# A change to a kernel

A Trainium2 kernel in Tile for eight cores. Each change is traced through the code before it is run; then its result is given, and at the end why.

## The inputs

From the reference program:

~~~python
kernel_name = 'mk_flamingo_gated_d1_seqx_r8_244991'
~~~

The reference program's inputs, by name, type and shape, before any split over the cores:

~~~text
x: bfloat16 [2, 512, 128]
ctx_768: bfloat16 [2, 154, 96]
g_xattn: bfloat16 [1]
g_ffn: bfloat16 [1]
L0_xattn_Wq: bfloat16 [128, 128]
L0_xattn_bq: bfloat16 [128]
L0_xattn_Wk: bfloat16 [96, 128]
L0_xattn_bk: bfloat16 [128]
L0_xattn_Wv: bfloat16 [96, 128]
L0_xattn_bv: bfloat16 [128]
L0_xattn_Wo: bfloat16 [128, 128]
L0_xattn_bo: bfloat16 [128]
L0_ffn_gate_w: bfloat16 [128, 8]
L0_ffn_w1: bfloat16 [8, 128, 512]
L0_ffn_b1: bfloat16 [8, 512]
L0_ffn_w2: bfloat16 [8, 512, 128]
L0_ffn_b2: bfloat16 [8, 128]
~~~

## The kernel

This version passes the check below.

~~~python
import numpy as np
import ml_dtypes
from concourse import mybir
BF = mybir.dt.bfloat16
F16 = mybir.dt.float16
F32 = mybir.dt.float32
AF = mybir.ActivationFunctionType
OP = mybir.AluOpType
AX = mybir.AxisListType
def input_shard_spec():
    return {
        "x": ("core_a", ("core_b", "hbm"), None),
        "ctx_768": ("core_a", None, None),
    }
def _consts():
    c = np.zeros((128, 404), np.float32)
    c[:, 0:128] = np.eye(128)
    c[:, 128:256] = np.eye(128) - 1.0 / 128
    p = np.arange(128)
    for j in range(4):
        c[:, 256 + j] = ((p // 8) % 4) == j
    for h in range(16):
        c[:, 260 + h] = (p // 8) == h
    c[:, 276:404] = 1.0
    return c.astype(ml_dtypes.bfloat16)
def kernel(tc, ins, outs):
    nc = tc.nc
    out = outs[0]
    pe, dve, act, pool = nc.tensor, nc.vector, nc.scalar, nc.gpsimd
    const_d = nc.inline_tensor(_consts(), name="const_pack")
    with tc.sbuf_pool(name="sb", bufs=1) as sb, tc.psum_pool(name="ps", bufs=1) as ps:
        def S(shape, dt, name):
            return sb.tile(shape, dt, name=name)
        def P(shape, dt, name, bank):
            return ps.tile(shape, dt, name=name, offset=bank * 2048)
        cst = S([128, 404], BF, "cst")
        x_s = S([128, 128], BF, "x_s")
        c_s = S([128, 96], BF, "c_s")
        c_r = S([32, 96], BF, "c_r")
        wk = S([97, 128], BF, "wk")
        wv = S([97, 128], BF, "wv")
        wq = S([128, 128], BF, "wq")
        wo = S([128, 128], BF, "wo")
        bq = S([128, 1], BF, "bq")
        bo = S([128, 1], BF, "bo")
        gw = S([128, 8], BF, "gw")
        g2 = S([128, 2], BF, "g2")
        w1 = S([128, 8, 512], BF, "w1")
        w2 = S([128, 8, 4, 128], BF, "w2")
        b1z = S([128, 512], BF, "b1z")
        b2z = S([128, 128], BF, "b2z")
        ctx = ins["ctx_768"]
        nc.sync.dma_start(out=x_s[:], in_=ins["x"][0, :, :])
        nc.scalar.dma_start(out=cst[:], in_=const_d[:, :])
        nc.sync.dma_start(out=c_s[:], in_=ctx[0, 0:128, :])
        nc.scalar.dma_start(out=c_r[0:26, :], in_=ctx[0, 128:154, :])
        nc.sync.dma_start(out=wk[0:96, :], in_=ins["L0_xattn_Wk"][:, :])
        nc.scalar.dma_start(out=wq[:], in_=ins["L0_xattn_Wq"][:, :])
        nc.sync.dma_start(out=wk[96:97, :], in_=ins["L0_xattn_bk"][:].unsqueeze(0))
        nc.scalar.dma_start(out=bq[:], in_=ins["L0_xattn_bq"][:].unsqueeze(1))
        nc.sync.dma_start(out=wv[0:96, :], in_=ins["L0_xattn_Wv"][:, :])
        nc.scalar.dma_start(out=wo[:], in_=ins["L0_xattn_Wo"][:, :])
        nc.sync.dma_start(out=wv[96:97, :], in_=ins["L0_xattn_bv"][:].unsqueeze(0))
        act.preload_act_table_set("natural_log_exp_and_others")
        pool.memset(b1z[:], 0.0)
        pool.memset(b2z[:], 0.0)
        nc.gpsimd.dma_start(out=g2[:, 0:1], in_=ins["g_xattn"][:].unsqueeze(0).to_broadcast([128, 1]))
        nc.gpsimd.dma_start(out=g2[:, 1:2], in_=ins["g_ffn"][:].unsqueeze(0).to_broadcast([128, 1]))
        nc.gpsimd.dma_start(out=gw[:], in_=ins["L0_ffn_gate_w"][:, :])
        nc.gpsimd.dma_start(out=bo[:], in_=ins["L0_xattn_bo"][:].unsqueeze(1))
        w1_d = ins["L0_ffn_w1"].rearrange("e d h -> d e h")
        w2_d = ins["L0_ffn_w2"].rearrange("e (p c) d -> p e (c d)", c=4)
        for i in range(2):
            nc.sync.dma_start(out=w1[:, 4 * i : 4 * i + 4, :], in_=w1_d[:, 4 * i : 4 * i + 4, :])
        for i in range(2):
            nc.sync.dma_start(out=w2[:, 4 * i : 4 * i + 4, :, :].rearrange("p e c d -> p e (c d)"), in_=w2_d[:, 4 * i : 4 * i + 4, :])
        nc.gpsimd.dma_start(out=b1z[0:8, :], in_=ins["L0_ffn_b1"][:, :])
        nc.gpsimd.dma_start(out=b2z[0:8, :], in_=ins["L0_ffn_b2"][:, :])
        ident = cst[:, 0:128]
        cmat = cst[:, 128:256]
        ones = cst[:, 276:404]
        cT = S([97, 256], BF, "cT")
        dve.memset(cT[:], 0.0)
        dve.memset(cT[96:97, 0:128], 1.0)
        dve.memset(cT[96:97, 128:256].rearrange("p (g k) -> p g k", g=4)[:, :, 0:26], 1.0)
        Rl = S([128, 4, 128], F16, "Rl")
        pool.memset(Rl[:], 0.0)
        Vm = S([128, 4, 160], F16, "Vm")
        pool.memset(Vm[:], 0.0)
        Vr = S([128, 544], F16, "Vr")
        pool.memset(Vr[:], 0.0)
        OM = S([128, 160], F16, "OM")
        dve.memset(OM[:], 0.0)
        dve.memset(OM[:].rearrange("p (j f) -> p j f", f=40)[:, :, 0:8], 1.0)
        OR = S([128, 544], F16, "OR")
        dve.memset(OR[:], 0.0)
        for g in range(4):
            dve.memset(OR[32 * g : 32 * g + 26, :].rearrange("p (c f) -> p c f", f=136)[:, :, 32 * g : 32 * g + 8], 1.0)
        OH = S([128, 128], F16, "OH")
        pool.memset(OH[:], 0.0)
        p_xT = P([128, 128], BF, "p_xT", 0)
        pe.transpose(p_xT[:], x_s[:], ident)
        xT = S([128, 128], BF, "xT")
        dve.tensor_copy(xT[:], p_xT[:])
        st1 = S([128, 6], F32, "st1")
        ag1 = S([128, 2], F32, "ag1")
        dve.bn_stats(st1[:], x_s[:])
        dve.bn_aggr(ag1[:], st1[:])
        eps = S([128, 1], F32, "eps")
        pool.memset(eps[:], 1e-5)
        ln1 = S([128, 1], F32, "ln1")
        rs1 = S([128, 1], F32, "rs1")
        act.activation(ln1[:], ag1[:, 1:2], AF.Ln, bias=eps[:])
        act.activation(rs1[:], ln1[:], AF.Exp, scale=-0.5)
        p_W = P([128, 128], F32, "p_W", 5)
        pe.matmul(p_W[:], lhsT=cmat, rhs=wq[:])
        wqc = S([128, 128], F16, "wqc")
        act.activation(wqc[:], p_W[:], AF.Copy)
        p_XW = P([128, 128], F32, "p_XW", 3)
        pe.matmul(p_XW[:], lhsT=xT[:], rhs=wqc[:])
        XW = S([128, 128], F16, "XW")
        act.activation(XW[:], p_XW[:], AF.Copy)
        dg1 = S([128, 128], F16, "dg1")
        dve.tensor_scalar(dg1[:], ident, rs1[:], None, OP.mult)
        p_Q = P([128, 128], F32, "p_Q", 5)
        pe.matmul(p_Q[:], lhsT=XW[:], rhs=dg1[:])
        QT = S([128, 128], F16, "QT")
        dve.tensor_scalar(QT[:], p_Q[:], bq[:], None, OP.add)
        p_cT = P([96, 160], BF, "p_cT", 1)
        pe.transpose(p_cT[:, 0:128], c_s[:], ident)
        pe.transpose(p_cT[:, 128:154], c_r[0:26, :], cst[0:26, 0:26])
        act.activation(cT[0:96, 0:128], p_cT[:, 0:128], AF.Copy)
        dve.tensor_copy(
            cT[0:96, 128:256].rearrange("p (g k) -> p g k", g=4)[:, :, 0:26],
            p_cT[:, 128:154].unsqueeze(1).to_broadcast([96, 4, 26]),
        )
        p_K = P([128, 160], F32, "p_K", 2)
        pe.matmul(p_K[:], lhsT=wk[:], rhs=cT[:, 0:160])
        Km = S([128, 4, 160], F16, "Km")
        maskf = S([128, 4], F32, "maskf")
        pool.tensor_copy(maskf[:], cst[:, 256:260])
        for j in range(4):
            if j % 2 == 0:
                dve.tensor_scalar(Km[:, j, :], p_K[:], maskf[:, j : j + 1], None, OP.mult)
            else:
                act.activation(Km[:, j, :], p_K[:], AF.Copy, scale=maskf[:, j : j + 1])
        for g in range(4):
            s = slice(32 * g, 32 * g + 32)
            pool.tensor_copy(Rl[s, :, 32 * g : 32 * g + 32], Km[s, :, 128:160])
        p_V = P([128, 256], F32, "p_V", 4)
        pe.matmul(p_V[:, 0:128], lhsT=cT[:, 0:128], rhs=wv[:])
        pe.matmul(p_V[:, 128:256], lhsT=cT[:, 128:256], rhs=wv[:])
        dve.tensor_copy(
            Vm[:].rearrange("p q (j f) -> p q j f", f=40)[:, :, :, 0:8],
            p_V[:, 0:128].rearrange("p (q j d) -> p q j d", q=4, j=4),
        )
        for g in range(4):
            s = slice(32 * g, 32 * g + 32)
            o = Vr[s, :].rearrange("p (c f) -> p c f", f=136)[:, :, 32 * g : 32 * g + 8]
            i = p_V[s, 128 + 32 * g : 160 + 32 * g].rearrange("p (c d) -> p c d", c=4)
            dve.tensor_copy(o, i)
        ga = S([128, 2], F32, "ga")
        gsn = S([128, 2], F32, "gsn")
        gt = S([128, 2], F32, "gt")
        dve.scalar_tensor_tensor(ga[:], g2[:], -1.0, g2[:], OP.mult, OP.max)
        dve.tensor_scalar(gsn[:], g2[:], 0.0, 2.0, OP.is_ge, OP.mult)
        ge = S([128, 2], F32, "ge")
        act.activation(ge[:], ga[:], AF.Exp, scale=-2.0)
        gd = S([128, 2], F32, "gd")
        gr = S([128, 2], F32, "gr")
        gn = S([128, 2], F32, "gn")
        dve.tensor_scalar(gd[:], ge[:], 1.0, None, OP.add)
        dve.reciprocal(gr[:], gd[:])
        dve.tensor_scalar(gn[:], ge[:], -1.0, 1.0, OP.mult, OP.add)
        dve.scalar_tensor_tensor(gn[:], gsn[:], -1.0, gn[:], OP.add, OP.mult)
        dve.tensor_tensor(gt[:], gn[:], gr[:], OP.mult)
        M = S([128, 264], F16, "M")
        pool.tensor_copy(M[:, 0:128], cmat)
        pool.tensor_copy(M[:, 136:264], ident)
        p_g = P([128, 8], F32, "p_g", 7)
        pe.matmul(p_g[:], lhsT=cmat, rhs=gw[:])
        dve.tensor_copy(M[:, 128:136], p_g[:])
        p_oT = P([128, 128], BF, "p_oT", 6)
        pe.transpose(p_oT[:], wo[:], ident)
        woT = S([128, 128], BF, "woT")
        dve.tensor_copy(woT[:], p_oT[:])
        p_wm = P([128, 264], F32, "p_wm", 6)
        pe.matmul(p_wm[:], lhsT=woT[:], rhs=M[:])
        WoM = S([128, 264], F16, "WoM")
        dve.tensor_scalar(WoM[:], p_wm[:], gt[:, 0:1], None, OP.mult)
        p_bo = P([1, 264], F32, "p_bo", 7)
        pe.matmul(p_bo[:], lhsT=bo[:], rhs=M[:])
        boM = S([1, 264], F16, "boM")
        dve.tensor_scalar(boM[:], p_bo[:], gt[0:1, 0:1], None, OP.mult)
        p_S = P([128, 4, 512], F32, "p_S", 0)
        for j in range(4):
            for q in range(4):
                s = slice(32 * q, 32 * q + 32)
                pe.matmul(p_S[:, q, 128 * j : 128 * j + 128], lhsT=Km[s, j, 0:128], rhs=QT[s, :])
        p_R = P([128, 4, 128], F32, "p_R", 4)
        for c in range(4):
            pe.matmul(p_R[:, c, :], lhsT=Rl[:, c, :], rhs=QT[:])
        Pm = S([128, 4, 4, 128], BF, "Pm")
        Pr = S([128, 4, 128], BF, "Pr")
        p_O = P([128, 128], F32, "p_O", 5)
        p_Z = P([128, 128], F32, "p_Z", 7)
        sc = float(8 ** -0.5)
        for j in (0, 1, 4, 2, 3):
            if j < 4:
                act.activation(Pm[:, j, :, :], p_S[:, :, 128 * j : 128 * j + 128], AF.Exp, scale=sc)
                for q in range(4):
                    s = slice(32 * q, 32 * q + 32)
                    kw = dict(start=j == 0, stop=j == 3, skip_group_check=True)
                    pe.matmul(p_O[s, :], lhsT=Vm[:, q, 32 * j : 32 * j + 32], rhs=Pm[:, j, q, :], **kw)
                for q in range(4):
                    s = slice(32 * q, 32 * q + 32)
                    kw = dict(start=j == 0, stop=j == 3, skip_group_check=True)
                    pe.matmul(p_Z[s, :], lhsT=OM[:, 32 * j : 32 * j + 32], rhs=Pm[:, j, q, :], **kw)
            else:
                act.activation(Pr[:], p_R[:], AF.Exp, scale=sc)
                for c in range(4):
                    kw = dict(start=False, stop=False, skip_group_check=True)
                    pe.matmul(p_O[:], lhsT=Vr[:, 128 * c : 128 * c + 128], rhs=Pr[:, c, :], **kw)
                    pe.matmul(p_Z[:], lhsT=OR[:, 128 * c : 128 * c + 128], rhs=Pr[:, c, :], **kw)
        rZ = S([128, 128], F32, "rZ")
        oT = S([128, 128], F16, "oT")
        dve.reciprocal(rZ[:], p_Z[:])
        dve.tensor_tensor(oT[:], p_O[:], rZ[:], OP.mult)
        p_X = P([128, 264], F32, "p_X", 6)
        pe.matmul(p_X[:], lhsT=xT[:], rhs=M[:], start=True, stop=False)
        pe.matmul(p_X[:], lhsT=cst[0:1, 276:404], rhs=boM[:], start=False, stop=False)
        pe.matmul(p_X[:], lhsT=oT[:], rhs=WoM[:], start=False, stop=True)
        sq = S([128, 128], F32, "sq")
        ssq = S([128, 1], F32, "ssq")
        ln2 = S([128, 1], F32, "ln2")
        rs2 = S([128, 1], F32, "rs2")
        act.activation(sq[:], p_X[:, 0:128], AF.Square, accum_out=ssq[:])
        act.activation(ln2[:], ssq[:], AF.Ln, scale=1.0 / 128, bias=eps[:])
        act.activation(rs2[:], ln2[:], AF.Exp, scale=-0.5)
        act.preload_act_table_set("gelu_and_others")
        mx = S([128, 1], F32, "mx")
        dve.tensor_reduce(mx[:], p_X[:, 128:136], AX.X, OP.max)
        oh32 = S([128, 8], F32, "oh32")
        dve.tensor_scalar(oh32[:], p_X[:, 128:136], mx[:], None, OP.is_equal)
        dve.tensor_copy(OH[:, 0:8], oh32[:])
        dg = S([128, 8, 128], F16, "dg")
        for e in range(8):
            if e % 4 == 3:
                pool.tensor_scalar(dg[:, e, :], ident, oh32[:, e : e + 1], None, OP.mult)
            else:
                dve.tensor_scalar(dg[:, e, :], ident, oh32[:, e : e + 1], None, OP.mult)
        xn = S([128, 128], F16, "xn")
        dve.tensor_scalar(xn[:], p_X[:, 0:128], rs2[:], None, OP.mult)
        p_oh = P([128, 128], F32, "p_oh", 5)
        pe.matmul(p_oh[:], lhsT=OH[:], rhs=ident)
        ohT = S([128, 128], F16, "ohT")
        act.activation(ohT[:], p_oh[:], AF.Copy)
        xm = S([128, 8, 128], F16, "xm")
        for i in range(2):
            p_m = P([128, 4, 128], F32, f"p_m{i}", i)
            pe.matmul(p_m[:], lhsT=xn[:], rhs=dg[:, 4 * i : 4 * i + 4, :])
            if i == 0:
                dve.tensor_copy(xm[:, 0:4, :], p_m[:])
            else:
                act.activation(xm[:, 4:8, :], p_m[:], AF.Copy)
        hx = S([128, 1], F32, "hx")
        hr = S([128, 1], F32, "hr")
        dve.tensor_scalar(hr[:], rs2[:], 0.5, None, OP.mult)
        dve.scalar_tensor_tensor(hx[:], mx[:], -1.0, hr[:], OP.mult, OP.mult)
        th = S([128, 8], F32, "th")
        act.activation(th[:], p_X[:, 128:136], AF.Tanh, scale=hr[:], bias=hx[:])
        td = S([128, 8], F32, "td")
        tr = S([128, 8], F32, "tr")
        te = S([128, 8], F32, "te")
        ts = S([128, 1], F32, "ts")
        tw = S([128, 1], F32, "tw")
        Gs = S([128, 8], F32, "Gs")
        sg = S([128, 1], F32, "sg")
        dve.tensor_scalar(td[:], th[:], -1.0, 1.0, OP.mult, OP.add)
        dve.reciprocal(tr[:], td[:])
        dve.scalar_tensor_tensor(te[:], th[:], 1.0, tr[:], OP.add, OP.mult)
        dve.tensor_reduce(ts[:], te[:], AX.X, OP.add)
        dve.reciprocal(tw[:], ts[:])
        dve.tensor_tensor(sg[:], tw[:], gt[:, 1:2], OP.mult)
        dve.tensor_scalar(Gs[:], oh32[:], sg[:], None, OP.mult)
        x1 = S([128, 128], F32, "x1")
        act.activation(x1[:], p_X[:, 136:264], AF.Copy)
        h = S([128, 4, 128], BF, "h")
        b1v = b1z[:].rearrange("p (m c) -> p m c", c=4)
        for c in range(4):
            p_h = P([128, 128], F32, f"p_h{c}", 2 + (c % 2))
            pe.matmul(p_h[:], lhsT=b1v[:, :, c], rhs=ohT[:], start=True, stop=False)
            for e in range(8):
                w1v = w1[:, e, :].rearrange("p (m c) -> p m c", c=4)
                pe.matmul(p_h[:], lhsT=w1v[:, :, c], rhs=xm[:, e, :], start=False, stop=e == 7)
            act.activation(h[:, c, :], p_h[:], AF.Gelu)
        p_B = P([128, 128], F32, "p_B", 4)
        pe.matmul(p_B[:], lhsT=ohT[:], rhs=b2z[:])
        acc = S([128, 128], F32, "acc0")
        dve.scalar_tensor_tensor(acc[:], p_B[:], sg[:], x1[:], OP.mult, OP.add)
        mine = S([128, 128], BF, "mine")
        for e in range(8):
            p_Y = P([128, 128], F32, f"p_Y{e}", (0, 1, 5, 7)[e % 4])
            for c in range(4):
                pe.matmul(p_Y[:], lhsT=h[:, c, :], rhs=w2[:, e, c, :], start=c == 0, stop=c == 3)
            nacc = mine if e == 7 else S([128, 128], F32, f"acc{e + 1}")
            dve.scalar_tensor_tensor(nacc[:], p_Y[:], Gs[:, e : e + 1], acc[:], OP.mult, OP.add)
            acc = nacc
        every = S([128, 1024], BF, "every")
        with tc.collective(replica_groups=[list(range(8))], shared_outs=[every[:]], sems=1) as cc:
            (recv,) = cc.sems
            cc.remote_dma_broadcast_einops(every[:], mine[:], remote_sem=recv, repeat="R (p f) d -> S (R p) (f d)", sizes={"f": 8})
            cc.wait_inc(recv, 16, acquire=[every[:]])
        nc.sync.dma_start(out=out[:, :, :].flatten().rearrange("(p f) -> p f", p=128), in_=every[:])
~~~

## The check

Each version is built for the chip and then run in the instruction-level simulator with its race detector on. The run must end, and the outputs must be finite and agree with the reference within bounds. A version can fail by a data race, a semaphore race, a deadlock, NaN or inf, wrong values, a read of memory that it has not written, or a refusal by the build. The simulator fills memory that was never written with NaN and refuses most reads of bytes that still belong to an earlier tile. Tile gives a tile its slot at its first write; tiles of one tag take their slots in the order in which the code first writes them, while other ready work may be reordered; a deadlock over slots is found when the kernel is built.

## Change 1, to the kernel above

~~~diff
--- before.py
+++ after.py
@@ -1,9 +1,8 @@
-import numpy as np
-import ml_dtypes
 from concourse import mybir
 BF = mybir.dt.bfloat16
 F16 = mybir.dt.float16
 F32 = mybir.dt.float32
+I32 = mybir.dt.int32
 AF = mybir.ActivationFunctionType
 OP = mybir.AluOpType
 AX = mybir.AxisListType
@@ -12,31 +11,20 @@
         "x": ("core_a", ("core_b", "hbm"), None),
         "ctx_768": ("core_a", None, None),
     }
-def _consts():
-    c = np.zeros((128, 404), np.float32)
-    c[:, 0:128] = np.eye(128)
-    c[:, 128:256] = np.eye(128) - 1.0 / 128
-    p = np.arange(128)
-    for j in range(4):
-        c[:, 256 + j] = ((p // 8) % 4) == j
-    for h in range(16):
-        c[:, 260 + h] = (p // 8) == h
-    c[:, 276:404] = 1.0
-    return c.astype(ml_dtypes.bfloat16)
 def kernel(tc, ins, outs):
     nc = tc.nc
     out = outs[0]
     pe, dve, act, pool = nc.tensor, nc.vector, nc.scalar, nc.gpsimd
-    const_d = nc.inline_tensor(_consts(), name="const_pack")
     with tc.sbuf_pool(name="sb", bufs=1) as sb, tc.psum_pool(name="ps", bufs=1) as ps:
         def S(shape, dt, name):
             return sb.tile(shape, dt, name=name)
-        def P(shape, dt, name, bank):
-            return ps.tile(shape, dt, name=name, offset=bank * 2048)
-        cst = S([128, 404], BF, "cst")
+        def P(shape, dt, name, bank, off=0):
+            return ps.tile(shape, dt, name=name, offset=bank * 2048 + off)
+        ident = S([128, 128], BF, "ident")
+        onesb = S([128, 128], BF, "onesb")
+        cmat = S([128, 128], BF, "cmat")
         x_s = S([128, 128], BF, "x_s")
-        c_s = S([128, 96], BF, "c_s")
-        c_r = S([32, 96], BF, "c_r")
+        c_s = S([77, 192], BF, "c_s")
         wk = S([97, 128], BF, "wk")
         wv = S([97, 128], BF, "wv")
         wq = S([128, 128], BF, "wq")
@@ -49,46 +37,43 @@
         w2 = S([128, 8, 4, 128], BF, "w2")
         b1z = S([128, 512], BF, "b1z")
         b2z = S([128, 128], BF, "b2z")
-        ctx = ins["ctx_768"]
+        act.preload_act_table_set("natural_log_exp_and_others")
         nc.sync.dma_start(out=x_s[:], in_=ins["x"][0, :, :])
-        nc.scalar.dma_start(out=cst[:], in_=const_d[:, :])
-        nc.sync.dma_start(out=c_s[:], in_=ctx[0, 0:128, :])
-        nc.scalar.dma_start(out=c_r[0:26, :], in_=ctx[0, 128:154, :])
+        nc.sync.dma_start(out=wq[:], in_=ins["L0_xattn_Wq"][:, :])
+        nc.sync.dma_start(out=c_s[:], in_=ins["ctx_768"][0, :, :].rearrange("(p t) d -> p (t d)", t=2))
         nc.sync.dma_start(out=wk[0:96, :], in_=ins["L0_xattn_Wk"][:, :])
-        nc.scalar.dma_start(out=wq[:], in_=ins["L0_xattn_Wq"][:, :])
-        nc.sync.dma_start(out=wk[96:97, :], in_=ins["L0_xattn_bk"][:].unsqueeze(0))
-        nc.scalar.dma_start(out=bq[:], in_=ins["L0_xattn_bq"][:].unsqueeze(1))
         nc.sync.dma_start(out=wv[0:96, :], in_=ins["L0_xattn_Wv"][:, :])
-        nc.scalar.dma_start(out=wo[:], in_=ins["L0_xattn_Wo"][:, :])
-        nc.sync.dma_start(out=wv[96:97, :], in_=ins["L0_xattn_bv"][:].unsqueeze(0))
-        act.preload_act_table_set("natural_log_exp_and_others")
-        pool.memset(b1z[:], 0.0)
-        pool.memset(b2z[:], 0.0)
-        nc.gpsimd.dma_start(out=g2[:, 0:1], in_=ins["g_xattn"][:].unsqueeze(0).to_broadcast([128, 1]))
-        nc.gpsimd.dma_start(out=g2[:, 1:2], in_=ins["g_ffn"][:].unsqueeze(0).to_broadcast([128, 1]))
-        nc.gpsimd.dma_start(out=gw[:], in_=ins["L0_ffn_gate_w"][:, :])
-        nc.gpsimd.dma_start(out=bo[:], in_=ins["L0_xattn_bo"][:].unsqueeze(1))
+        nc.sync.dma_start(out=wo[:], in_=ins["L0_xattn_Wo"][:, :])
         w1_d = ins["L0_ffn_w1"].rearrange("e d h -> d e h")
         w2_d = ins["L0_ffn_w2"].rearrange("e (p c) d -> p e (c d)", c=4)
         for i in range(2):
             nc.sync.dma_start(out=w1[:, 4 * i : 4 * i + 4, :], in_=w1_d[:, 4 * i : 4 * i + 4, :])
-        for i in range(2):
             nc.sync.dma_start(out=w2[:, 4 * i : 4 * i + 4, :, :].rearrange("p e c d -> p e (c d)"), in_=w2_d[:, 4 * i : 4 * i + 4, :])
-        nc.gpsimd.dma_start(out=b1z[0:8, :], in_=ins["L0_ffn_b1"][:, :])
-        nc.gpsimd.dma_start(out=b2z[0:8, :], in_=ins["L0_ffn_b2"][:, :])
-        ident = cst[:, 0:128]
-        cmat = cst[:, 128:256]
-        ones = cst[:, 276:404]
+        pool.dma_start(out=wk[96:97, :], in_=ins["L0_xattn_bk"][:].unsqueeze(0))
+        pool.affine_select(ident[:], onesb[:], pattern=[[-1, 128]], compare_op=OP.is_equal, fill=0.0, base=0, channel_multiplier=1)
+        pool.dma_start(out=bq[:], in_=ins["L0_xattn_bq"][:].unsqueeze(1))
+        pool.dma_start(out=wv[96:97, :], in_=ins["L0_xattn_bv"][:].unsqueeze(0))
+        pool.dma_start(out=g2[:, 0:1], in_=ins["g_xattn"][:].unsqueeze(0).to_broadcast([128, 1]))
+        pool.dma_start(out=g2[:, 1:2], in_=ins["g_ffn"][:].unsqueeze(0).to_broadcast([128, 1]))
+        pool.dma_start(out=gw[:], in_=ins["L0_ffn_gate_w"][:, :])
+        pool.dma_start(out=bo[:], in_=ins["L0_xattn_bo"][:].unsqueeze(1))
+        pool.dma_start(out=b1z[0:8, :], in_=ins["L0_ffn_b1"][:, :])
+        pool.dma_start(out=b2z[0:8, :], in_=ins["L0_ffn_b2"][:, :])
+        dve.memset(onesb[:], 1.0)
+        negb = S([128, 128], BF, "negb")
+        dve.memset(negb[:], -1.0)
         cT = S([97, 256], BF, "cT")
         dve.memset(cT[:], 0.0)
         dve.memset(cT[96:97, 0:128], 1.0)
         dve.memset(cT[96:97, 128:256].rearrange("p (g k) -> p g k", g=4)[:, :, 0:26], 1.0)
-        Rl = S([128, 4, 128], F16, "Rl")
-        pool.memset(Rl[:], 0.0)
+        dve.memset(b1z[:], 0.0)
+        dve.memset(b2z[:], 0.0)
+        Krd = S([128, 128], F16, "Krd")
+        dve.memset(Krd[:], 0.0)
         Vm = S([128, 4, 160], F16, "Vm")
-        pool.memset(Vm[:], 0.0)
+        dve.memset(Vm[:], 0.0)
         Vr = S([128, 544], F16, "Vr")
-        pool.memset(Vr[:], 0.0)
+        dve.memset(Vr[:], 0.0)
         OM = S([128, 160], F16, "OM")
         dve.memset(OM[:], 0.0)
         dve.memset(OM[:].rearrange("p (j f) -> p j f", f=40)[:, :, 0:8], 1.0)
@@ -96,39 +81,60 @@
         dve.memset(OR[:], 0.0)
         for g in range(4):
             dve.memset(OR[32 * g : 32 * g + 26, :].rearrange("p (c f) -> p c f", f=136)[:, :, 32 * g : 32 * g + 8], 1.0)
-        OH = S([128, 128], F16, "OH")
-        pool.memset(OH[:], 0.0)
+        GsP = S([128, 128], F16, "GsP")
+        dve.memset(GsP[:], 0.0)
+        dve.tensor_scalar(cmat[:], ident[:], -1.0 / 128, None, OP.add)
+        mask = S([128, 4], F32, "mask")
+        dve.tensor_reduce(mask[:], ident[:].rearrange("p (q j d) -> p j q d", q=4, j=4), AX.XY, OP.add)
+        def newton_rsqrt(var, name):
+            v = S([128, 1], F32, name + "v")
+            h = S([128, 1], F32, name + "h")
+            s = S([128, 1], I32, name + "s")
+            dve.tensor_scalar(v[:], var, 1e-5, None, OP.add)
+            dve.tensor_scalar(h[:], v[:], -0.5, None, OP.mult)
+            dve.tensor_scalar(s[:], v[:].bitcast(I32), 1, None, OP.logical_shift_right)
+            yi = S([128, 1], I32, name + "yi")
+            dve.tensor_scalar(yi[:], s[:], -1.0, float(0x5F3759DF), OP.mult, OP.add)
+            y = yi[:].bitcast(F32)
+            for k in range(3):
+                a = S([128, 1], F32, f"{name}a{k}")
+                n = S([128, 1], F32, f"{name}y{k}")
+                dve.scalar_tensor_tensor(a[:], y, h[:], y, OP.mult, OP.mult)
+                dve.scalar_tensor_tensor(n[:], a[:], 1.5, y, OP.add, OP.mult)
+                y = n[:]
+            return y
         p_xT = P([128, 128], BF, "p_xT", 0)
-        pe.transpose(p_xT[:], x_s[:], ident)
+        pe.transpose(p_xT[:], x_s[:], ident[:])
         xT = S([128, 128], BF, "xT")
-        dve.tensor_copy(xT[:], p_xT[:])
+        act.activation(xT[:], p_xT[:], AF.Copy)
         st1 = S([128, 6], F32, "st1")
         ag1 = S([128, 2], F32, "ag1")
         dve.bn_stats(st1[:], x_s[:])
         dve.bn_aggr(ag1[:], st1[:])
-        eps = S([128, 1], F32, "eps")
-        pool.memset(eps[:], 1e-5)
-        ln1 = S([128, 1], F32, "ln1")
-        rs1 = S([128, 1], F32, "rs1")
-        act.activation(ln1[:], ag1[:, 1:2], AF.Ln, bias=eps[:])
-        act.activation(rs1[:], ln1[:], AF.Exp, scale=-0.5)
-        p_W = P([128, 128], F32, "p_W", 5)
-        pe.matmul(p_W[:], lhsT=cmat, rhs=wq[:])
-        wqc = S([128, 128], F16, "wqc")
-        act.activation(wqc[:], p_W[:], AF.Copy)
+        p_cs = P([128, 128], F32, "p_cs", 5)
+        pe.matmul(p_cs[:], lhsT=negb[:], rhs=wq[:])
+        ncs = S([128, 128], F32, "ncs")
+        act.activation(ncs[:], p_cs[:], AF.Copy)
         p_XW = P([128, 128], F32, "p_XW", 3)
-        pe.matmul(p_XW[:], lhsT=xT[:], rhs=wqc[:])
+        pe.matmul(p_XW[:], lhsT=xT[:], rhs=wq[:])
         XW = S([128, 128], F16, "XW")
-        act.activation(XW[:], p_XW[:], AF.Copy)
+        dve.scalar_tensor_tensor(XW[:], ncs[:], ag1[:, 0:1], p_XW[:], OP.mult, OP.add)
+        rs1 = newton_rsqrt(ag1[:, 1:2], "r1")
         dg1 = S([128, 128], F16, "dg1")
-        dve.tensor_scalar(dg1[:], ident, rs1[:], None, OP.mult)
+        dve.tensor_scalar(dg1[:], ident[:], rs1, None, OP.mult)
         p_Q = P([128, 128], F32, "p_Q", 5)
         pe.matmul(p_Q[:], lhsT=XW[:], rhs=dg1[:])
-        QT = S([128, 128], F16, "QT")
-        dve.tensor_scalar(QT[:], p_Q[:], bq[:], None, OP.add)
+        QT = S([128, 4, 128], F16, "QT")
+        bqm = S([128, 4], F32, "bqm")
+        dve.tensor_scalar(bqm[:], mask[:], bq[:], None, OP.mult)
+        for j in range(4):
+            if j % 2 == 0:
+                dve.tensor_scalar(QT[:, j, :], p_Q[:], mask[:, j : j + 1], bqm[:, j : j + 1], OP.mult, OP.add)
+            else:
+                act.activation(QT[:, j, :], p_Q[:], AF.Identity, bias=bqm[:, j : j + 1], scale=mask[:, j : j + 1])
         p_cT = P([96, 160], BF, "p_cT", 1)
-        pe.transpose(p_cT[:, 0:128], c_s[:], ident)
-        pe.transpose(p_cT[:, 128:154], c_r[0:26, :], cst[0:26, 0:26])
+        pe.transpose(p_cT[:, 0:77], c_s[:, 0:96], ident[0:77, 0:77])
+        pe.transpose(p_cT[:, 77:154], c_s[:, 96:192], ident[0:77, 0:77])
         act.activation(cT[0:96, 0:128], p_cT[:, 0:128], AF.Copy)
         dve.tensor_copy(
             cT[0:96, 128:256].rearrange("p (g k) -> p g k", g=4)[:, :, 0:26],
@@ -136,17 +142,11 @@
         )
         p_K = P([128, 160], F32, "p_K", 2)
         pe.matmul(p_K[:], lhsT=wk[:], rhs=cT[:, 0:160])
-        Km = S([128, 4, 160], F16, "Km")
-        maskf = S([128, 4], F32, "maskf")
-        pool.tensor_copy(maskf[:], cst[:, 256:260])
-        for j in range(4):
-            if j % 2 == 0:
-                dve.tensor_scalar(Km[:, j, :], p_K[:], maskf[:, j : j + 1], None, OP.mult)
-            else:
-                act.activation(Km[:, j, :], p_K[:], AF.Copy, scale=maskf[:, j : j + 1])
+        K = S([128, 128], F16, "K")
+        act.activation(K[:], p_K[:, 0:128], AF.Copy)
         for g in range(4):
             s = slice(32 * g, 32 * g + 32)
-            pool.tensor_copy(Rl[s, :, 32 * g : 32 * g + 32], Km[s, :, 128:160])
+            dve.tensor_copy(Krd[s, 32 * g : 32 * g + 32], p_K[s, 128:160])
         p_V = P([128, 256], F32, "p_V", 4)
         pe.matmul(p_V[:, 0:128], lhsT=cT[:, 0:128], rhs=wv[:])
         pe.matmul(p_V[:, 128:256], lhsT=cT[:, 128:256], rhs=wv[:])
@@ -159,6 +159,42 @@
             o = Vr[s, :].rearrange("p (c f) -> p c f", f=136)[:, :, 32 * g : 32 * g + 8]
             i = p_V[s, 128 + 32 * g : 160 + 32 * g].rearrange("p (c d) -> p c d", c=4)
             dve.tensor_copy(o, i)
+        p_S = P([128, 4, 512], F32, "p_S", 0)
+        for j in range(4):
+            for q in range(4):
+                s = slice(32 * q, 32 * q + 32)
+                pe.matmul(p_S[:, q, 128 * j : 128 * j + 128], lhsT=K[s, :], rhs=QT[s, j, :])
+        p_R = P([128, 4, 128], F32, "p_R", 4)
+        pe.matmul(p_R[:], lhsT=Krd[:], rhs=QT[:])
+        Pm = S([128, 4, 4, 128], BF, "Pm")
+        Pr = S([128, 4, 128], BF, "Pr")
+        p_O = P([128, 128], F32, "p_O", 5)
+        p_Z = P([128, 128], F32, "p_Z", 7)
+        sc = float(8 ** -0.5)
+        for j in (0, 1, 4, 2, 3):
+            if j < 4:
+                act.activation(Pm[:, j, :, :], p_S[:, :, 128 * j : 128 * j + 128], AF.Exp, scale=sc)
+                kw = dict(start=j == 0, stop=j == 3, skip_group_check=True)
+                for q in range(4):
+                    s = slice(32 * q, 32 * q + 32)
+                    pe.matmul(p_Z[s, :], lhsT=OM[:, 32 * j : 32 * j + 32], rhs=Pm[:, j, q, :], **kw)
+                for q in range(4):
+                    s = slice(32 * q, 32 * q + 32)
+                    pe.matmul(p_O[s, :], lhsT=Vm[:, q, 32 * j : 32 * j + 32], rhs=Pm[:, j, q, :], **kw)
+            else:
+                act.activation(Pr[:], p_R[:], AF.Exp, scale=sc)
+                kw = dict(start=False, stop=False, skip_group_check=True)
+                for c in range(4):
+                    pe.matmul(p_Z[:], lhsT=OR[:, 128 * c : 128 * c + 128], rhs=Pr[:, c, :], **kw)
+                    pe.matmul(p_O[:], lhsT=Vr[:, 128 * c : 128 * c + 128], rhs=Pr[:, c, :], **kw)
+        lnZ = S([128, 128], F32, "lnZ")
+        rZ = S([128, 128], F32, "rZ")
+        oT = S([128, 128], F16, "oT")
+        act.activation(lnZ[:], p_Z[:], AF.Ln)
+        last_exp = act.activation(rZ[:], lnZ[:], AF.Exp, scale=-1.0)
+        dve.tensor_tensor(oT[:], p_O[:], rZ[:], OP.mult)
+        with tc.issue_after(last_exp.ins):
+            act.preload_act_table_set("gelu_and_others")
         ga = S([128, 2], F32, "ga")
         gsn = S([128, 2], F32, "gsn")
         gt = S([128, 2], F32, "gt")
@@ -174,101 +210,50 @@
         dve.tensor_scalar(gn[:], ge[:], -1.0, 1.0, OP.mult, OP.add)
         dve.scalar_tensor_tensor(gn[:], gsn[:], -1.0, gn[:], OP.add, OP.mult)
         dve.tensor_tensor(gt[:], gn[:], gr[:], OP.mult)
-        M = S([128, 264], F16, "M")
-        pool.tensor_copy(M[:, 0:128], cmat)
-        pool.tensor_copy(M[:, 136:264], ident)
+        M = S([128, 136], F16, "M")
+        pool.tensor_copy(M[:, 8:136], ident[:])
         p_g = P([128, 8], F32, "p_g", 7)
-        pe.matmul(p_g[:], lhsT=cmat, rhs=gw[:])
-        dve.tensor_copy(M[:, 128:136], p_g[:])
+        pe.matmul(p_g[:], lhsT=cmat[:], rhs=gw[:])
+        dve.tensor_copy(M[:, 0:8], p_g[:])
         p_oT = P([128, 128], BF, "p_oT", 6)
-        pe.transpose(p_oT[:], wo[:], ident)
+        pe.transpose(p_oT[:], wo[:], ident[:])
         woT = S([128, 128], BF, "woT")
         dve.tensor_copy(woT[:], p_oT[:])
-        p_wm = P([128, 264], F32, "p_wm", 6)
+        p_wm = P([128, 136], F32, "p_wm", 6)
         pe.matmul(p_wm[:], lhsT=woT[:], rhs=M[:])
-        WoM = S([128, 264], F16, "WoM")
+        WoM = S([128, 136], F16, "WoM")
         dve.tensor_scalar(WoM[:], p_wm[:], gt[:, 0:1], None, OP.mult)
-        p_bo = P([1, 264], F32, "p_bo", 7)
+        p_bo = P([1, 136], F32, "p_bo", 7)
         pe.matmul(p_bo[:], lhsT=bo[:], rhs=M[:])
-        boM = S([1, 264], F16, "boM")
+        boM = S([1, 136], F16, "boM")
         dve.tensor_scalar(boM[:], p_bo[:], gt[0:1, 0:1], None, OP.mult)
-        p_S = P([128, 4, 512], F32, "p_S", 0)
-        for j in range(4):
-            for q in range(4):
-                s = slice(32 * q, 32 * q + 32)
-                pe.matmul(p_S[:, q, 128 * j : 128 * j + 128], lhsT=Km[s, j, 0:128], rhs=QT[s, :])
-        p_R = P([128, 4, 128], F32, "p_R", 4)
-        for c in range(4):
-            pe.matmul(p_R[:, c, :], lhsT=Rl[:, c, :], rhs=QT[:])
-        Pm = S([128, 4, 4, 128], BF, "Pm")
-        Pr = S([128, 4, 128], BF, "Pr")
-        p_O = P([128, 128], F32, "p_O", 5)
-        p_Z = P([128, 128], F32, "p_Z", 7)
-        sc = float(8 ** -0.5)
-        for j in (0, 1, 4, 2, 3):
-            if j < 4:
-                act.activation(Pm[:, j, :, :], p_S[:, :, 128 * j : 128 * j + 128], AF.Exp, scale=sc)
-                for q in range(4):
-                    s = slice(32 * q, 32 * q + 32)
-                    kw = dict(start=j == 0, stop=j == 3, skip_group_check=True)
-                    pe.matmul(p_O[s, :], lhsT=Vm[:, q, 32 * j : 32 * j + 32], rhs=Pm[:, j, q, :], **kw)
-                for q in range(4):
-                    s = slice(32 * q, 32 * q + 32)
-                    kw = dict(start=j == 0, stop=j == 3, skip_group_check=True)
-                    pe.matmul(p_Z[s, :], lhsT=OM[:, 32 * j : 32 * j + 32], rhs=Pm[:, j, q, :], **kw)
-            else:
-                act.activation(Pr[:], p_R[:], AF.Exp, scale=sc)
-                for c in range(4):
-                    kw = dict(start=False, stop=False, skip_group_check=True)
-                    pe.matmul(p_O[:], lhsT=Vr[:, 128 * c : 128 * c + 128], rhs=Pr[:, c, :], **kw)
-                    pe.matmul(p_Z[:], lhsT=OR[:, 128 * c : 128 * c + 128], rhs=Pr[:, c, :], **kw)
-        rZ = S([128, 128], F32, "rZ")
-        oT = S([128, 128], F16, "oT")
-        dve.reciprocal(rZ[:], p_Z[:])
-        dve.tensor_tensor(oT[:], p_O[:], rZ[:], OP.mult)
-        p_X = P([128, 264], F32, "p_X", 6)
+        p_X = P([128, 136], F32, "p_X", 6)
         pe.matmul(p_X[:], lhsT=xT[:], rhs=M[:], start=True, stop=False)
-        pe.matmul(p_X[:], lhsT=cst[0:1, 276:404], rhs=boM[:], start=False, stop=False)
+        pe.matmul(p_X[:], lhsT=onesb[0:1, :], rhs=boM[:], start=False, stop=False)
         pe.matmul(p_X[:], lhsT=oT[:], rhs=WoM[:], start=False, stop=True)
-        sq = S([128, 128], F32, "sq")
-        ssq = S([128, 1], F32, "ssq")
-        ln2 = S([128, 1], F32, "ln2")
-        rs2 = S([128, 1], F32, "rs2")
-        act.activation(sq[:], p_X[:, 0:128], AF.Square, accum_out=ssq[:])
-        act.activation(ln2[:], ssq[:], AF.Ln, scale=1.0 / 128, bias=eps[:])
-        act.activation(rs2[:], ln2[:], AF.Exp, scale=-0.5)
-        act.preload_act_table_set("gelu_and_others")
+        st2 = S([128, 6], F32, "st2")
+        ag2 = S([128, 2], F32, "ag2")
+        dve.bn_stats(st2[:], p_X[:, 8:136])
+        dve.bn_aggr(ag2[:], st2[:])
+        x1 = S([128, 128], F16, "x1")
+        dve.tensor_scalar(x1[:], p_X[:, 8:136], ag2[:, 0:1], None, OP.subtract)
+        rs2 = newton_rsqrt(ag2[:, 1:2], "r2")
+        dg2 = S([128, 128], F16, "dg2")
+        dve.tensor_scalar(dg2[:], ident[:], rs2, None, OP.mult)
+        p_n = P([128, 128], F32, "p_n", 7)
+        pe.matmul(p_n[:], lhsT=x1[:], rhs=dg2[:])
+        xnT = S([128, 128], F16, "xnT")
+        dve.tensor_copy(xnT[:], p_n[:])
         mx = S([128, 1], F32, "mx")
-        dve.tensor_reduce(mx[:], p_X[:, 128:136], AX.X, OP.max)
-        oh32 = S([128, 8], F32, "oh32")
-        dve.tensor_scalar(oh32[:], p_X[:, 128:136], mx[:], None, OP.is_equal)
-        dve.tensor_copy(OH[:, 0:8], oh32[:])
-        dg = S([128, 8, 128], F16, "dg")
-        for e in range(8):
-            if e % 4 == 3:
-                pool.tensor_scalar(dg[:, e, :], ident, oh32[:, e : e + 1], None, OP.mult)
-            else:
-                dve.tensor_scalar(dg[:, e, :], ident, oh32[:, e : e + 1], None, OP.mult)
-        xn = S([128, 128], F16, "xn")
-        dve.tensor_scalar(xn[:], p_X[:, 0:128], rs2[:], None, OP.mult)
-        p_oh = P([128, 128], F32, "p_oh", 5)
-        pe.matmul(p_oh[:], lhsT=OH[:], rhs=ident)
-        ohT = S([128, 128], F16, "ohT")
-        act.activation(ohT[:], p_oh[:], AF.Copy)
-        xm = S([128, 8, 128], F16, "xm")
-        for i in range(2):
-            p_m = P([128, 4, 128], F32, f"p_m{i}", i)
-            pe.matmul(p_m[:], lhsT=xn[:], rhs=dg[:, 4 * i : 4 * i + 4, :])
-            if i == 0:
-                dve.tensor_copy(xm[:, 0:4, :], p_m[:])
-            else:
-                act.activation(xm[:, 4:8, :], p_m[:], AF.Copy)
+        dve.tensor_reduce(mx[:], p_X[:, 0:8], AX.X, OP.max)
+        oh = S([128, 8], F32, "oh")
+        dve.tensor_scalar(oh[:], p_X[:, 0:8], mx[:], None, OP.is_equal)
         hx = S([128, 1], F32, "hx")
         hr = S([128, 1], F32, "hr")
-        dve.tensor_scalar(hr[:], rs2[:], 0.5, None, OP.mult)
+        dve.tensor_scalar(hr[:], rs2, 0.5, None, OP.mult)
         dve.scalar_tensor_tensor(hx[:], mx[:], -1.0, hr[:], OP.mult, OP.mult)
         th = S([128, 8], F32, "th")
-        act.activation(th[:], p_X[:, 128:136], AF.Tanh, scale=hr[:], bias=hx[:])
+        act.activation(th[:], p_X[:, 0:8], AF.Tanh, scale=hr[:], bias=hx[:])
         td = S([128, 8], F32, "td")
         tr = S([128, 8], F32, "tr")
         te = S([128, 8], F32, "te")
@@ -282,33 +267,41 @@
         dve.tensor_reduce(ts[:], te[:], AX.X, OP.add)
         dve.reciprocal(tw[:], ts[:])
         dve.tensor_tensor(sg[:], tw[:], gt[:, 1:2], OP.mult)
-        dve.tensor_scalar(Gs[:], oh32[:], sg[:], None, OP.mult)
-        x1 = S([128, 128], F32, "x1")
-        act.activation(x1[:], p_X[:, 136:264], AF.Copy)
-        h = S([128, 4, 128], BF, "h")
+        dve.tensor_scalar(Gs[:], oh[:], sg[:], None, OP.mult)
+        dve.tensor_copy(GsP[:, 0:8], Gs[:])
+        x1r = S([128, 128], F32, "x1r")
+        dve.tensor_copy(x1r[:], p_X[:, 8:136])
         b1v = b1z[:].rearrange("p (m c) -> p m c", c=4)
-        for c in range(4):
-            p_h = P([128, 128], F32, f"p_h{c}", 2 + (c % 2))
-            pe.matmul(p_h[:], lhsT=b1v[:, :, c], rhs=ohT[:], start=True, stop=False)
-            for e in range(8):
-                w1v = w1[:, e, :].rearrange("p (m c) -> p m c", c=4)
-                pe.matmul(p_h[:], lhsT=w1v[:, :, c], rhs=xm[:, e, :], start=False, stop=e == 7)
-            act.activation(h[:, c, :], p_h[:], AF.Gelu)
-        p_B = P([128, 128], F32, "p_B", 4)
-        pe.matmul(p_B[:], lhsT=ohT[:], rhs=b2z[:])
-        acc = S([128, 128], F32, "acc0")
-        dve.scalar_tensor_tensor(acc[:], p_B[:], sg[:], x1[:], OP.mult, OP.add)
-        mine = S([128, 128], BF, "mine")
+        acc = None
+        ybank = (5, 7, 6)
         for e in range(8):
-            p_Y = P([128, 128], F32, f"p_Y{e}", (0, 1, 5, 7)[e % 4])
+            p_h = P([128, 4, 128], F32, f"p_h{e}", e % 5)
+            w1v = w1[:, e, :].rearrange("p (m c) -> p m c", c=4)
+            sel = ident[:, e : e + 1].to_broadcast([128, 128])
+            for c in range(4):
+                pe.matmul(p_h[:, c, :], lhsT=b1v[:, :, c], rhs=sel, start=c == 0, stop=False, skip_group_check=True)
+            for c in range(4):
+                pe.matmul(p_h[:, c, :], lhsT=w1v[:, :, c], rhs=xnT[:], start=False, stop=c == 3, skip_group_check=True)
+            h = S([128, 4, 128], BF, f"h{e}")
+            act.activation(h[:], p_h[:], AF.Gelu)
+            if e == 0:
+                p_gt = P([128, 128], F32, "p_gt", 6)
+                pe.matmul(p_gt[:], lhsT=GsP[:], rhs=ident[:])
+                GsT = S([128, 128], F16, "GsT")
+                dve.tensor_copy(GsT[:], p_gt[:])
+                p_B = P([128, 128], F32, "p_B", 6)
+                pe.matmul(p_B[:], lhsT=GsT[:], rhs=b2z[:])
+                acc = S([128, 128], F32, "acc0")
+                dve.tensor_tensor(acc[:], p_B[:], x1r[:], OP.add)
+            p_Y = P([128, 128], F32, f"p_Y{e}", ybank[e % 3])
             for c in range(4):
                 pe.matmul(p_Y[:], lhsT=h[:, c, :], rhs=w2[:, e, c, :], start=c == 0, stop=c == 3)
-            nacc = mine if e == 7 else S([128, 128], F32, f"acc{e + 1}")
+            nacc = S([128, 128], BF, "mine") if e == 7 else S([128, 128], F32, f"acc{e + 1}")
             dve.scalar_tensor_tensor(nacc[:], p_Y[:], Gs[:, e : e + 1], acc[:], OP.mult, OP.add)
             acc = nacc
         every = S([128, 1024], BF, "every")
         with tc.collective(replica_groups=[list(range(8))], shared_outs=[every[:]], sems=1) as cc:
             (recv,) = cc.sems
-            cc.remote_dma_broadcast_einops(every[:], mine[:], remote_sem=recv, repeat="R (p f) d -> S (R p) (f d)", sizes={"f": 8})
+            cc.remote_dma_broadcast_einops(every[:], acc[:], remote_sem=recv, repeat="R (p f) d -> S (R p) (f d)", sizes={"f": 8})
             cc.wait_inc(recv, 16, acquire=[every[:]])
         nc.sync.dma_start(out=out[:, :, :].flatten().rearrange("(p f) -> p f", p=128), in_=every[:])
~~~

### Trace

1. Hunks in order.
 - Header: numpy, `_consts` and `const_d` go; `I32` arrives; `P` gains `off=0`, never used.
 - Tiles: `cst` becomes `ident`, `onesb`, `cmat`; `c_s` becomes [77,192].
 - Load block: sync loads are reordered. The pool queue gets `affine_select` and the small loads. The memsets of `b1z`, `b2z`, `cT`, `Krd`, `Vm`, `Vr`, `OM`, `OR`, `GsP` go to dve after them.
 - `newton_rsqrt` replaces Ln/Exp. `ncs`/`XW` replace the centred Wq. `QT` becomes [128,4,128] with the head mask; `K` and `Krd` replace `Km` and `Rl`.
 - Attention moves ahead of the gate arithmetic; `rZ` comes from Ln and Exp.
 - `M` shrinks to 136 columns and `p_X` with it. `dg`, `xm` and `ohT` go.
 - The FFN runs every expert on every token: `p_h{e}` in bank e % 5, `p_Y{e}` in banks 5, 7, 6. `mine` is now a tile made in the loop.

2. Who writes `onesb`, and when is it first read? Lines mentioning it, in program order, after `onesb = S([128, 128], BF, "onesb")`:
 - `pool.affine_select(ident[:], onesb[:], pattern=[[-1, 128]], compare_op=OP.is_equal, fill=0.0, base=0, channel_multiplier=1)`
 - later, `dve.memset(onesb[:], 1.0)`
 - much later, `lhsT=onesb[0:1, :]`.
 Between the tile call and the `affine_select` stand only DMAs, into `x_s`, `wq`, `c_s`, `wk`, `wv`, `wo`, `w1` and `w2`. None writes `onesb`. So the first access to `onesb` in trace order is a read.

3. Could the tracker place the memset before that read? Dependencies come from each tile's access history as instructions are traced. At the `affine_select` the history of `onesb` is empty, so no read-after-write edge exists. When the memset is traced, the history holds one reader, so the edge drawn is write-after-read: the memset must wait for the `affine_select`. The order is therefore fixed the wrong way round. Different engines do not rescue it, because the only semaphore drawn delays dve behind pool.

4. What does the read return? The predicate is base + partition − column == 0. For p = 0 column 0 is kept from `onesb`; for p = 64 column 64; for p = 127 column 127. All other elements take `fill=0.0`. The kept diagonal is 128 elements of memory that nothing wrote, filled with NaN by the simulator. Every core does the same.

5. Where does it go? `cmat` = ident − 1/128 has a NaN diagonal. `mask` sums eight columns per head, and the head that contains column p is NaN. `pe.transpose(p_xT[:], x_s[:], ident[:])` takes `ident` too. If the read itself were let through, NaN would follow at once. The read comes before any of that.

6. A second question of slots: the tile takes its slot at the first write, and here a read precedes that write. With `bufs=1` and a distinct name no other tile's release is needed. Whether the builder refuses a read of a slotless tile is not shown by the printed lines. That leaves a small share for a refusal or a build-time stall.

7. Does the same inversion occur elsewhere? `pool.dma_start(out=b1z[0:8, :], ...)` and the one for `b2z[0:8, :]` are traced before `dve.memset(b1z[:], 0.0)` and `dve.memset(b2z[:], 0.0)`. The memset covers all 128 partitions, and the write-after-write edge makes it wait for the DMA. Rows 0..7 are then zero and the biases are lost. If those inputs are non-zero this is a wrong-value fault, masked by the earlier one. Rows 8..127 are written by the memset before the first matmul, so they cause no unwritten read.

8. Other memsets: `cT`, `Krd`, `Vm`, `Vr`, `OM`, `OR` and `GsP` are zeroed before their partial writes. `negb` is set before `p_cs` reads it. `wk[96:97]` and `wv[96:97]` touch a row disjoint from `0:96`, and both are loaded before use.

9. Context order: `c_s` puts row 2p + t at partition p. Transposing t = 0 fills columns 0..76 and t = 1 fills 77..153. K and V use the same permutation and softmax sums over keys, so this is consistent. Columns 154..159 of `p_cT` are not read.

10. Newton: a = −0.5·v·y², n = (a + 1.5)·y, three times. That is the right recurrence, and the fp32 rounding of the integer seed (the Trainium skill's VectorE page says integer operands are exact only below 2^24) shifts the seed only slightly. The LN: `ncs` = −colsum(Wq), times the mean, plus xWq, equals the centred product.

11. Scores: for j = 0, q = 0, `K[0:32]` against `QT[0:32, 0]` gives bank 0, columns 0..127; j = 3, q = 3 gives bank 3, columns 384..511. `Krd` is block diagonal, so `p_R` row 32g + k holds quadrant g, and the four head columns fill one bank of 512 fp32.

12. FFN groups: c = 0 of the bias has `start=True`, which by the Trainium skill's PSUM page clears the bits of the whole bank in the written quadrants. The c = 1..3 bias matmuls find clear bits and overwrite, and the w1 matmuls then add. Correct in order on TensorE. `p_h` uses banks 0..4 and `p_Y` 5, 7, 6, so `p_gt` and `p_B` in bank 6 meet only `p_Y2` and the finished `p_X`. Unselected experts are multiplied by a zero `Gs`.

13. `ge` uses Exp in text after the gelu preload. The Trainium skill says a compiler pass puts in the loads an activation needs, so this looks like cost; the printed lines do not settle it further.

14. Weighing. The lost biases (step 7) would come late. The `affine_select` on never-written `onesb` is certain on every schedule, since the only edge puts the memset after it, and it is among the first compute instructions. The forecast is a stop on a read of unwritten memory, with NaN as the same fault seen later.

Verdict before the run: it reads memory that it has not written, or goes out of bounds (chance of passing: 3 in 100).

### Result

The version read memory that it had not written, or went out of bounds.

~~~text
concourse.bass_interp.WorkerFailure: Worker process crashed during simulation: 1 (exit code 1), 2 (exit code 1), 3 (exit code 1), 4 (exit code 1), 5 (exit code 1), 7 (exit code 1)
Worker 1 raised RuntimeError: Attempt to read data for sbuf tensor onesb_101 (id: 7) accessed memory that's uninitialized
(The other workers' errors are in this exception's `raised`, and on stderr.)
~~~

## Trying a fix

Step 2 found this fault: the message's `onesb_101` is tile `onesb`, read by `affine_select` before `dve.memset(onesb[:], 1.0)`. The memset must be traced first. Step 7's inversion on `b1z` and `b2z` is the same slip, so their memsets move above the bias loads too.

~~~diff
--- before.py
+++ after.py
@@ -50,4 +50,7 @@
             nc.sync.dma_start(out=w1[:, 4 * i : 4 * i + 4, :], in_=w1_d[:, 4 * i : 4 * i + 4, :])
             nc.sync.dma_start(out=w2[:, 4 * i : 4 * i + 4, :, :].rearrange("p e c d -> p e (c d)"), in_=w2_d[:, 4 * i : 4 * i + 4, :])
+        dve.memset(onesb[:], 1.0)
+        dve.memset(b1z[:], 0.0)
+        dve.memset(b2z[:], 0.0)
         pool.dma_start(out=wk[96:97, :], in_=ins["L0_xattn_bk"][:].unsqueeze(0))
         pool.affine_select(ident[:], onesb[:], pattern=[[-1, 128]], compare_op=OP.is_equal, fill=0.0, base=0, channel_multiplier=1)
@@ -60,5 +63,4 @@
         pool.dma_start(out=b1z[0:8, :], in_=ins["L0_ffn_b1"][:, :])
         pool.dma_start(out=b2z[0:8, :], in_=ins["L0_ffn_b2"][:, :])
-        dve.memset(onesb[:], 1.0)
         negb = S([128, 128], BF, "negb")
         dve.memset(negb[:], -1.0)
@@ -67,6 +69,4 @@
         dve.memset(cT[96:97, 0:128], 1.0)
         dve.memset(cT[96:97, 128:256].rearrange("p (g k) -> p g k", g=4)[:, :, 0:26], 1.0)
-        dve.memset(b1z[:], 0.0)
-        dve.memset(b2z[:], 0.0)
         Krd = S([128, 128], F16, "Krd")
         dve.memset(Krd[:], 0.0)
~~~

The select then waits for written ones, and each bias load lands on rows already zeroed. No tile, byte or semaphore is added. The stop hid everything later: the integer seed of `newton_rsqrt`, the `Exp` traced after the gelu preload, and the second context transpose, which starts at odd bf16 column 77, where PSUM takes 4-byte words. That transpose is the largest remaining risk; the matmul groups and bank reuse recount correctly, so a pass is likelier than not. Chance of passing: 70 in 100.

The patched version stopped with an error in the simulator.

~~~text
concourse.bass_interp.WorkerFailure: Worker process crashed during simulation: 1 (exit code 1), 4 (exit code 1), 5 (exit code 1), 6 (exit code 1), 7 (exit code 1), 8 (exit code 1)
Worker 1 raised ValueError: Offset 77 is not aligned to 4
(The other workers' errors are in this exception's `raised`, and on stderr.)
~~~

### A second try, on top of the first

The first fault is gone; one it hid now shows. Offset 77 matches the second context transpose, `p_cT[:, 77:154]`: bf16 column 77 is byte 154, halfway through a 4-byte word. The Trainium skill's PSUM page says a 2-byte transpose writes whole words, pairing slots, so an odd start misplaces elements and an odd count of 77 zeroes the half-word after it. The change set this off by splitting the context into two blocks of 77; before, the starts were 0 and 128 and the counts even. Each block needs an aligned start and an even count. Padding `c_s` to 80 zeroed rows gives starts 0 and 80. The copies must then skip the padding: 64 keys of each block fill columns 0..127, and 13 of each form the 26 of the tail.

~~~diff
--- before.py
+++ after.py
@@ -25,5 +25,5 @@
         cmat = S([128, 128], BF, "cmat")
         x_s = S([128, 128], BF, "x_s")
-        c_s = S([77, 192], BF, "c_s")
+        c_s = S([80, 192], BF, "c_s")
         wk = S([97, 128], BF, "wk")
         wv = S([97, 128], BF, "wv")
@@ -41,5 +41,6 @@
         nc.sync.dma_start(out=x_s[:], in_=ins["x"][0, :, :])
         nc.sync.dma_start(out=wq[:], in_=ins["L0_xattn_Wq"][:, :])
-        nc.sync.dma_start(out=c_s[:], in_=ins["ctx_768"][0, :, :].rearrange("(p t) d -> p (t d)", t=2))
+        dve.memset(c_s[:], 0.0)
+        nc.sync.dma_start(out=c_s[0:77, :], in_=ins["ctx_768"][0, :, :].rearrange("(p t) d -> p (t d)", t=2))
         nc.sync.dma_start(out=wk[0:96, :], in_=ins["L0_xattn_Wk"][:, :])
         nc.sync.dma_start(out=wv[0:96, :], in_=ins["L0_xattn_Wv"][:, :])
@@ -134,10 +135,11 @@
                 act.activation(QT[:, j, :], p_Q[:], AF.Identity, bias=bqm[:, j : j + 1], scale=mask[:, j : j + 1])
         p_cT = P([96, 160], BF, "p_cT", 1)
-        pe.transpose(p_cT[:, 0:77], c_s[:, 0:96], ident[0:77, 0:77])
-        pe.transpose(p_cT[:, 77:154], c_s[:, 96:192], ident[0:77, 0:77])
-        act.activation(cT[0:96, 0:128], p_cT[:, 0:128], AF.Copy)
+        pe.transpose(p_cT[:, 0:80], c_s[:, 0:96], ident[0:80, 0:80])
+        pe.transpose(p_cT[:, 80:160], c_s[:, 96:192], ident[0:80, 0:80])
+        p_cTv = p_cT[:].rearrange("p (t k) -> p t k", t=2)
+        act.activation(cT[0:96, 0:128].rearrange("p (t k) -> p t k", t=2), p_cTv[:, :, 0:64], AF.Copy)
         dve.tensor_copy(
-            cT[0:96, 128:256].rearrange("p (g k) -> p g k", g=4)[:, :, 0:26],
-            p_cT[:, 128:154].unsqueeze(1).to_broadcast([96, 4, 26]),
+            cT[0:96, 128:256].rearrange("p (g k) -> p g k", g=4)[:, :, 0:26].rearrange("p g (t k) -> p g t k", t=2),
+            p_cTv[:, :, 64:77].unsqueeze(1).to_broadcast([96, 4, 2, 13]),
         )
         p_K = P([128, 160], F32, "p_K", 2)
~~~

Both transposes now start on a word and write 80 columns, so all 160 are written. The copies take 2·64 + 2·13 = 154 keys, each once; keys and values share the order, which the softmax sum ignores. The new risk is the four-dimensional broadcast copy, whose form matches the `Vm` copy. The integer seed and the late `Exp` remain untested, so later faults keep the chance short of certain. Chance of passing: 77 in 100.

The patched version passed the check.

The run confirms that both stops are gone; the patched version was not run on a chip. The second message names no tile and no unit: that it means bf16 column 77 of `p_cT` is read from the number, and the pass agrees with it. The patch cures both faults. The bias memsets, the 80-row padding and the new key split were not tested alone. The second try's "an even count" is not needed: with starts 0 and 80, the zeroed half-words are columns 77 and 157, which no copy reads. The padding adds a wait: the `c_s` load now waits for a memset. The second try likens its broadcast copy to the `Vm` copy, but that one has four dimensions and no broadcast.

## Why change 1 failed

Dependencies follow the order in which the code is traced: outside a run-time loop or a `tile_critical` body, and unless the kernel removes the dependency, a write of a tile traced after a read of it cannot feed that read, whichever engines run them. That rule comes from the way accesses are traced, and the first message bears it out. In the first kernel `ident` was a slice of `cst`, loaded by DMA from the inline constant, and the memsets of `b1z` and `b2z` stood before their loads.

A chip would be harmed: the identity's diagonal would hold whatever SBUF held, and every transpose and `cmat` uses it (not run).

The second fault has its own rule, from the Trainium skill's PSUM page: a transpose of 2-byte elements fills whole 4-byte words, so its output must start on a word. Started at an odd column, it puts its second element in the column before its first. The first kernel's even starts kept clear of this. On a chip the wrong keys would be silent, by that page (not run); the simulator refuses the offset.

The trace in hindsight. The forecast was right, by the right cause: step 3, with steps 2 and 4, decided it. The result closes step 6: the build accepted the read.

False steps:

Step 2, "stand only DMAs": `act.preload_act_table_set` stands there too; it does not write `onesb`.

Step 5, "sums eight columns per head": each j sums 4 × 8 = 32 columns.

Step 9, "so this is consistent": the second transpose starts at odd column 77. By the word-pair rule its second element lands in column 76, over a key, and column 152 gets zero. The first try's run stopped at that offset. The patched version starts the transpose at column 80.

Step 12, "meet only `p_Y2` and the finished `p_X`": bank 6 also holds `p_Y5`, and earlier `p_oT` and `p_wm`.

Step 13 was left open. The patched version keeps that `Exp` after the preload in the text and passes, so it causes no failure of the check; its cost was not timed.

To carry over. When a change replaces a loaded constant by one built on chip, find in program order the first read of each source tile and check that the write of the bytes it reads stands above it; check likewise that a padding memset stands above any DMA whose bytes it covers. When a change splits a 2-byte transpose into blocks, check that each block starts on a 4-byte word of PSUM.
